# A change to a kernel

A Trainium2 kernel in raw Bass. Each change is traced through the code before it is run; then its result is given, and at the end why.

## The inputs

From the reference program:

~~~python
kernel_name = 'mk_flamingo_gated_d2_seqx_r8_b8f67b'
~~~

The reference program's inputs, by name, type and shape:

~~~text
x: float32 [4, 256, 256]
ctx_2048: float32 [4, 1601, 256]
g_xattn: float32 [2]
g_ffn: float32 [2]
L0_xattn_ln_w: float32 [256]
L0_xattn_ln_b: float32 [256]
L0_xattn_wq: float32 [2048, 256]
L0_xattn_wq_scale: float32 []
L0_xattn_q_in_scale: float32 [256]
L0_xattn_wqx: float32 [2048, 256]
L0_xattn_wqx_scale: float32 []
L0_xattn_qx_in_scale: float32 [256]
L0_xattn_wk: float32 [1024, 256]
L0_xattn_wk_scale: float32 []
L0_xattn_k_in_scale: float32 [256]
L0_xattn_wv: float32 [1024, 256]
L0_xattn_wv_scale: float32 []
L0_xattn_v_in_scale: float32 [256]
L0_xattn_w_kv_x: float32 [2048, 256]
L0_xattn_qln_w: float32 [128]
L0_xattn_qln_b: float32 [128]
L0_xattn_kln_w: float32 [128]
L0_xattn_kln_b: float32 [128]
L0_xattn_qxln_w: float32 [128]
L0_xattn_qxln_b: float32 [128]
L0_xattn_kxln_w: float32 [128]
L0_xattn_kxln_b: float32 [128]
L0_xattn_wproj: float32 [256, 4096]
L0_xattn_proj_w_scale: float32 []
L0_xattn_proj_in_scale: float32 []
L0_xattn_proj_smooth: float32 [4096]
L0_ffn_Wg: float32 [8, 256]
L0_ffn_W1: float32 [8, 128, 256]
L0_ffn_W2: float32 [8, 256, 128]
L0_ffn_W3: float32 [8, 128, 256]
L0_ffn_bias: float32 [8]
L1_xattn_Wq: float32 [256, 256]
L1_xattn_Wk: float32 [256, 256]
L1_xattn_Wv: float32 [256, 256]
L1_ffn_pweight: float32 [256, 256, 4]
L1_ffn_nweight: float32 [256, 256, 4]
L1_ffn_exps: float32 [4]
L1_ffn_bexps: float32 [4]
L1_ffn_mask_weight: float32 [4]
L1_ffn_scale: float32 [1]
L1_ffn_pbias: float32 [256, 4]
L1_ffn_nbias: float32 [256, 4]
L1_ffn_biasscale: float32 [1]
~~~

## The kernel

This version passes the check below. Parts that the changes do not touch are left out, as marked.

~~~python
import itertools
from contextlib import ExitStack
import concourse.bass as bass
from concourse import mybir
# ... lines 5 to 10 stand in the diff
P = 128
B, S, H = 4, 256, 256
SC = 1601
IC = H // P
NT = B * S // P
TB = S // P
D = 128
G = 8
HPG = 2
NQ = TB * HPG
KT = (SC + P - 1) // P
TAIL = SC - (KT - 1) * P
NGB = G * B
SELFC = KT * P
PCOLS = SELFC + S
KC = SC + S
KCOLS = KC + 2
KTILES = KT + TB
HALVES = ((0, 1024), (1024, PCOLS))
WCOLS = 2 * HPG * D + 4 * D
CQ, CQX, CK, CKX, CV, CVX = 0, 256, 512, 640, 768, 896
STAGE = 2 * IC * SC + 4 * IC * S
FF, NE = 128, 8
EH = NE // 2
NH1, D1 = 32, 8
HQ, R = NH1 // 4, 4 * D1
VC = D1 + 1
NBITS = 4
FP8_MAX = 448.0
EPS5, EPS6 = 1e-5, 1e-6
ROUND_F8 = 1.5 * 2.0 ** 20
LEAST_BITS, ROUND_BITS = 0x3C80, 0x0A40
ROUND_INT = 1.5 * 2.0 ** 23
NCH = 2 * G * HPG
WIDE = 8 * H
THREE = ((0, 0), (0, 1), (1, 0))
SQG = 4
SQC = (KC + P - 1) // P
SQW = P * SQC // SQG
RSC = KC + 15
BEFORE = 2 * STAGE + 2 * IC * WCOLS + 2 * SQG * SQW + 2 * SQW + 3 * 1024 + 2 * 2 * NQ * P + 2 * KCOLS + 2 * KTILES * D + 388
REST = (B - 1) * S
COLS = ["ln_w", "ln_b", "s_q", "s_qx", "s_k", "s_v"]
DCOLS = ["qln_w", "qln_b", "qxln_w", "qxln_b", "kxln_w", "kxln_b", "kln_w", "kln_b"]
SCAL = ["wq", "wqx", "wk", "wv", "pw", "pin", "gx0", "gx1", "gf0", "gf1", "scale", "bscale"]
KINDS = (("q", "wq", CQ, 256), ("qx", "wqx", CQX, 256), ("k", "wk", CK, 128), ("v", "wv", CV, 128))
QX, K, Q, V = (CQX, 256, 1), (CK, 128, 2), (CQ, 256, 0), (CV, 128, 3)
KX = (CKX, 128, None)
SEMS = """
x_in x_rest const_in w_in0 w_in1 ctx_in0 ctx_in1 ctx_in2 w_out wq_out ctx_out xq_out0 xq_out1
ident_zero ident_done mhalf_done w_sum w_cent gate_tanh consts_ready
ln_stats ln_aggr ln_eps ln_rs ln_out xw_turned xw_done
w_hi w_hi_pool w_lo_dve w_lo_pool ctx_hi ctx_lo_dve ctx_lo_pool
xq_scaled xq_step xq_added xq_done
ld_k ld_q ld_v ld_xq rs_row rs_in0 rs_in1
pa_full k_sq k_bias k_lo sums_out sums_in kr_pow v_hi v_lo st_done mv_done rs_pow nm_done normed
q_hi q_t32 q_lo pw_in pw_last pw_hi pw_lo acc_done
bank_full mm negmax exp_s sum_read p_pad p_hi p_lo s_hi s_lo
pt0_in0 pt0_in1 pt1_in0 pt1_in1 tv_done pv_free clipped y_exp y_mag y_add yq_done
wp_in0 wp_in1 wp_hi wp_lo proj_added
fw_tanh fw_coef fw_step
ffn_in ln2_turned ln2_hi ln2_lo ln2_x32 gate_full gate_exp rank_done route_step
# ... lines 73 to 79 stand in the diff
class Mem:
    pass
def w_view(t, c0):
    if c0 < CK:
        at, width, c = 2 * 2 * IC * D, 2 * HPG * D, c0
    elif c0 < CV:
        at, width, c = 0, 2 * D, c0 - CK
    else:
        at, width, c = 2 * 2 * IC * D + 2 * IC * 2 * HPG * D, 2 * D, c0 - CV
    return t[:, at:at + 2 * IC * width].rearrange("p (a i c) -> p a i c", a=2, i=IC)[:, :, :, c:]
def build(nc, A, out):
    m = Mem()
    whole = ExitStack()
    with whole:
        s = {n: whole.enter_context(nc.semaphore(n)) for n in SEMS}
        m.A, m.out = A, out
        m.w_split = nc.dram_tensor("w_split", (G, P, 2 * IC * WCOLS), BF16, kind="Internal").ap()
        m.context_d = nc.dram_tensor("context_d", (B, P, 2 * IC * SC), BF16, kind="Internal").ap()
        m.inputs_d = nc.dram_tensor("inputs_d", (B, P, 4 * IC * S), BF16, kind="Internal").ap()
        m.rs_d = nc.dram_tensor("rs_d", (2, P, SQC), F32, kind="Internal").ap()
        allocate(nc, m, whole)
        block = whole.enter_context(nc.Block())
        block.sync(lambda e: sp_program(e, m, s))
        block.gpsimd(lambda e: pool_program(e, m, s))
        block.vector(lambda e: dve_program(e, m, s))
        block.scalar(lambda e: act_program(e, m, s))
        block.tensor(lambda e: pe_program(e, m, s))
def allocate(nc, m, whole):
    def sb(ctx, name, shape, dt):
        return ctx.enter_context(nc.sbuf_tensor(name, shape, dt))
    def ps(name, shape, dt):
        return whole.enter_context(nc.psum_tensor(name, shape, dt))
    m.x = sb(whole, "x", [P, NT, H], F32)
    m.ident = sb(whole, "ident", [P, P], F32)
    m.mhalf = sb(whole, "mhalf", [P, 64], F32)
    m.cols = sb(whole, "cols", [P, len(COLS) * IC], F32)
    m.dcols = sb(whole, "dcols", [P, len(DCOLS)], F32)
    m.scal = sb(whole, "scal", [P, len(SCAL)], F32)
    m.gate = sb(whole, "gate", [P, 4], F32)
    m.rank = sb(whole, "rank", [P, NT, NE], F32)
    m.ones = sb(whole, "ones", [P, R], F32)
    m.wg = sb(whole, "wg", [P, IC, NE], F32)
    m.brow = sb(whole, "brow", [P, NE], F32)
    m.rsmc = sb(whole, "rsmc", [P, 2 * G * HPG], F32)
    m.st = sb(whole, "st", [P, NT, 6], F32)
    m.mv = sb(whole, "mv", [P, NT, 2], F32)
    m.rs = sb(whole, "rs", [P, NT], F32)
    m.l1_ffn_w = sb(whole, "l1_ffn_w", [P, 2, IC, H], BF16)
    m.l1_ffn_b = sb(whole, "l1_ffn_b", [P, H], F32)
    m.xr = sb(whole, "xr", [P, IC, REST], F32)
    m.ex = sb(whole, "ex", [P, IC, S], BF16)
    m.y32 = sb(whole, "y32", [P, IC, S], F32)
    m.xq = [sb(whole, f"xq{i}", [P, IC, S], BF16) for i in range(4)]
    m.score = ps("score", [P, 4 * 512], F32)
    m.tbs = ps("tb", [P, 2 * 512], F32)
    m.tb = [m.tbs[:, i * 512:(i + 1) * 512] for i in range(2)]
    m.pv = ps("pv", [P, 512], F32)
    m.pa = ps("pa", [P, 512], F32)
    with ExitStack() as attn:
        m.acc = sb(attn, "acc", [P, NT, H], F32)
        m.smc = sb(attn, "smc", [P, 2 * G * HPG], F32)
        m.wsum = [sb(attn, f"wsum{i}", [P, IC, 2], F32) for i in range(2)]
        m.rin = sb(attn, "rin", [P, 4 * IC], F32)
        m.win = sb(attn, "win", [P, 4 * IC], F32)
        with ExitStack() as c:
            sb(c, "free_start", [P, BEFORE], BF16)
            m.wf = [sb(c, "wf0", [P, IC, WCOLS], F32), None]
            sb(c, "free_keys", [P, 2 * 2 * NQ * P + 2 * KCOLS - 2 * IC * WCOLS], BF16)
            sb(c, "free_scores", [P, 2 * PCOLS], F32)
            m.cf = [sb(c, "cf0", [P, SC], F32), None]
            m.xn = sb(c, "xn", [P, NT, H], F32)
            sb(c, "free_values", [P, RSC + KTILES * D - SC - NT * H], F32)
            m.cf[1] = sb(c, "cf1", [P, SC], F32)
            sb(c, "free_prob", [P, PCOLS - SC], F32)
            sb(c, "free_prob1", [P, 2 * PCOLS], BF16)
            m.xw = sb(c, "xw", [P, IC, S], F32)
            sb(c, "free_turned", [P, IC, NT * P - S], F32)
            m.wf[1] = sb(c, "wf1", [P, IC, WCOLS], F32)
            m.wo = sb(c, "wo", [P, 2 * IC * WCOLS], BF16)
        with ExitStack() as c:
            m.stage = [sb(c, f"stage{i}", [P, STAGE], BF16) for i in range(2)]
            m.wsb = sb(c, "wsb", [P, 2 * IC * WCOLS], BF16)
            m.sq = sb(c, "sq", [P, SQG * SQW], F32)
            m.sqs = sb(c, "sqs", [P, SQW], F32)
            m.kn = [sb(c, f"kn{i}", [P, 512], F32) for i in range(2)]
            m.t32 = sb(c, "t32", [P, 512], F32)
            qt, kk, vv = [None, None], [None, None], [None, None]
            qt[0] = sb(c, "QT0", [P, 2, 2, NQ * P], BF16)
            kk[0] = sb(c, "KK0", [P, 2, KCOLS], BF16)
            vv[0] = sb(c, "VV0", [P, 2, KTILES, D], BF16)
            sb(c, "free_mid", [P, 194], F32)
            qt[1] = sb(c, "QT1", [P, 2, 2, NQ * P], BF16)
            kk[1] = sb(c, "KK1", [P, 2, KCOLS], BF16)
            m.S32 = [sb(c, f"S32_{i}", [P, PCOLS], F32) for i in range(2)]
            m.rsb = [m.x[:, :, :].rearrange("p t d -> p (t d)")[:, 0:RSC], sb(c, "rsb1", [P, RSC], F32)[:, :]]
            vv[1] = sb(c, "VV1", [P, 2, KTILES, D], BF16)
            m.QT, m.KK, m.VV = qt, kk, vv
            m.PB = [sb(c, f"PB{i}", [P, 2 * PCOLS], BF16) for i in range(2)]
            m.PT = [sb(c, f"PT{i}", [P, 2 * KTILES, 2 * P], BF16) for i in range(2)]
            m.catq = [sb(c, f"catq{i}", [P, 2 * NQ * P], BF16) for i in range(2)]
            m.wpr = sb(c, "wpr", [P, 2 * HPG * H], F32)
            m.wpb = sb(c, "wpb", [P, 2, 2 * HPG * H], BF16)
            m.ast = [sb(c, f"a_st{i}", [P, 4, 6], F32) for i in range(2)]
            m.amv = [sb(c, f"a_mv{i}", [P, 4, 2], F32) for i in range(2)]
            m.ars = [sb(c, f"a_rs{i}", [P, 4], F32) for i in range(2)]
            m.anm = [sb(c, f"a_nm{i}", [P, 4], F32) for i in range(2)]
            m.ssc = sb(c, "ssc", [P, SQC], F32)
            m.rr = sb(c, "rr", [P, SQC], F32)
            m.mxp = [sb(c, f"mxp{i}", [P, 1], F32) for i in range(2)]
            m.mx = [sb(c, f"mx{i}", [P, 2], F32) for i in range(2)]
            m.nmx = [sb(c, f"nmx{i}", [P, 2], F32) for i in range(2)]
            m.sums = [sb(c, f"sums{i}", [P, 2], F32) for i in range(2)]
            m.rsum = [sb(c, f"rsum{i}", [P, 2], F32) for i in range(2)]
            m.yq = [sb(c, f"yq{i}", [P, 512], BF16) for i in range(2)]
            m.ye = sb(c, "ye", [P, 512], BF16)
            m.ym = [sb(c, f"ym{i}", [P, 512], BF16) for i in range(2)]
            m.yt = sb(c, "yt", [P, 512], F32)
            m.rawh = sb(c, "rawh", [P, IC, 512], F32)[:, :, :]
        m.woh = flat(m.acc[:, NT // 2:, :]).bitcast(BF16)
        with ExitStack() as c:
            m.raw = [sb(c, f"raw{i}", [P, WIDE], F32) for i in range(2)]
            sb(c, "free_stage0", [P, STAGE - 4 * WIDE], BF16)
            m.w13 = sb(c, "w13", [P, 2, 2, IC, NE * FF], BF16)
            sb(c, "free_stage1", [P, STAGE - 4 * WIDE], BF16)
            m.w2 = sb(c, "w2", [P, 2, NE, H], BF16)
            m.f_xn = sb(c, "f_xn", [P, NT, H], F32)
            m.f_xT = sb(c, "f_xT", [P, 2, IC, NT * P], BF16)
            m.f_x32 = sb(c, "f_x32", [P, IC, NT * P], F32)
            m.route = {n: sb(c, "r_" + n, [P, NT, NE], F32) for n in (
                "ex", "sig", "s1", "eq", "key", "oh", "oh2", "ew")}
            m.route["rank"] = m.rank
            m.r_mx = sb(c, "r_mx", [P, NT], F32)
            m.f_th = [sb(c, f"f_th{i}", [P, 512], F32) for i in range(2)]
            m.f_g = [sb(c, f"f_g{i}", [P, 512], F32) for i in range(2)]
            sb(c, "free_small", [P, 3 * NE], F32)
            m.f_gT = [m.raw[0][:, :].bitcast(BF16)[:, i * 1024:(i + 1) * 1024].rearrange("p (a c) -> p a c", a=2)
                      for i in range(2)]
            m.w1 = sb(c, "l1_w", [P, 2, IC, 3 * H], BF16)
            stg = [sb(c, "l1_ctx0", [P, IC, 2, SC], BF16), None]
            qb = [sb(c, "QB0", [P, HQ, S], BF16), None]
            kt = [sb(c, "KT1_0", [P, HQ, KT * P], BF16), None]
            v1 = [sb(c, "V1_0", [P, KT, NH1, VC], F32), None]
            m.l1_xn = sb(c, "l1_xn", [P, TB, H], F32)
            m.l1_xT = sb(c, "l1_xT", [P, 2, IC, P], BF16)
            m.l1_st = sb(c, "l1_st", [P, TB, 6], F32)
# ... lines 225 to 230 stand in the diff
            m.l1_stack = [sb(c, f"l1_stack{i}", [P, NH1, 4, D1], BF16) for i in range(2)]
            m.praw = [sb(c, f"praw{i}", [P, WIDE], F32) for i in range(2)]
            m.b_pb = sb(c, "b_pb", [P, H, NBITS], F32)
            m.b_nb = sb(c, "b_nb", [P, H, NBITS], F32)
            m.b_bits = sb(c, "b_bits", [P, 3, NBITS], F32)
            m.b_w32 = sb(c, "b_w32", [P, IC, H], F32)
            m.b_coef = sb(c, "b_coef", [P, NBITS], F32)
            m.g_xn = sb(c, "g_xn", [P, TB, H], F32)
            m.g_xT = sb(c, "g_xT", [P, 2, IC, TB * P], BF16)
            m.OS = [sb(c, f"l1_O{i}", [P, S], F32) for i in range(2)]
            m.den = sb(c, "l1_den", [P, TB, 4], F32)
            m.att = sb(c, "l1_att", [P, TB, 4, D1], F32)
        with ExitStack() as c:
            stg[1] = sb(c, "l1_ctx1", [P, IC, 2, SC], BF16)
            qb[1] = sb(c, "QB1", [P, HQ, S], BF16)
            kt[1] = sb(c, "KT1_1", [P, HQ, KT * P], BF16)
            v1[1] = sb(c, "V1_1", [P, KT, NH1, VC], F32)
            m.P1 = [sb(c, f"P1_{i}", [P, 4 * S], F32) for i in range(4)]
        m.stg, m.QB, m.KT1, m.V1 = stg, qb, kt, v1
def col(m, n, ic):
    at = COLS.index(n) * IC + ic
    return m.cols[:, at:at + 1]
def dcol(m, n):
    return m.dcols[:, DCOLS.index(n):DCOLS.index(n) + 1]
def sc(m, n):
    return m.scal[:, SCAL.index(n):SCAL.index(n) + 1]
def flat(t):
    return t.rearrange("p a b -> p (a b)")
QUANT = (1, 2, 0, 3)
SCALES_AT = {11: (8,), 12: (9, 10), 13: (11,), 16: (12,), 17: (13,), 18: (14,), 19: (15,)}
STARTS_AT = {(11, "B"): 8, (12, "B"): 9, (13, "A"): 10, (13, "D"): 11, (16, "B"): 12, (17, "B"): 13, (18, "B"): 14, (19, "B"): 15}
ENDS_AT = {(12, "A"): 8, (12, "D"): 9, (13, "B"): 10, (14, "A"): 11, (17, "A"): 12, (18, "A"): 13, (19, "A"): 14, (20, "A"): 15}
ROUNDS_OUT = {13: (8, 9), 14: (10, 11), 18: (12,), 19: (13,), 20: (14,), 21: (15,)}
def raw_weights(m, g, c0, width):
    if g < 2:
        return m.wf[g][:, :, c0:c0 + width]
    return m.rawh[:, :, c0 % 512:c0 % 512 + width]
def split_weights(m, g, c0, width):
    if g == 0:
        return w_view(m.wsb, c0)[:, :, :, 0:width]
    if g == 1:
        return w_view(m.wo, c0)[:, :, :, 0:width]
    if c0 < CK:
        return m.woh.rearrange("p (a i c) -> p a i c", a=2, i=IC)[:, :, :, c0:c0 + width]
    at = (c0 - CK) // 256 * 1024
    return m.woh[:, at:at + 1024].rearrange("p (a i c) -> p a i c", a=2, i=IC)[:, :, :, c0 % 256:c0 % 256 + width]
def parts_of(g):
    return (QX, K, Q, V) if g < 2 else (V, KX, K, QX, Q)
def wait_weights(e, s, g, c0):
    if g < 2:
        e.wait_ge(s[f"w_in{g}"], 16)
    else:
        e.wait_ge(s[f"w_in{int(c0 < CK)}"], 16 * g)
def wait_split(e, s, g, keys):
    e.wait_ge(s["w_hi"], parts_before(g + 1) if not keys else parts_before(g) + 6)
    e.wait_ge(s["w_hi_pool"], plain_before(g + 1))
    e.wait_ge(s["w_lo_dve"], parts_before(g + 1) if not keys else parts_before(g) + 6)
    e.wait_ge(s["w_lo_pool"], plain_before(g + 1))
def parts_before(g):
    return 8 * min(g, 2) + 10 * max(g - 2, 0)
def plain_before(g):
    return 4 * min(g, 2) + 2 * max(g - 2, 0)
def wait_stored(e, s, g, keys):
    if g > 2:
        e.wait_ge(s["wq_out"], 16 * (g - 2))
    if not keys:
        e.wait_ge(s["w_out"], 32 * g)
PIECES = ((0, 0, SC), (1, 0, 801), (1, 801, SC))
def ctx_half(m, b, ic):
    o = 2 * ic * SC
    return m.stage[b % 2][:, o:o + 2 * SC].rearrange("p (a s) -> p a s", a=2)
def ctx_piece(m, b, i):
    ic, a, z = PIECES[i]
    if i == 0:
        raw = m.stage[b % 2][:, 2 * SC:4 * SC].bitcast(F32)
    elif i == 1:
        raw = m.rawh.rearrange("p i c -> p (i c)")[:, 0:z - a]
    elif b == 2:
        raw = flat(m.acc[:, NT // 2:, :])[:, 0:z - a]
    else:
# ... lines 311 to 317 left out
    at = 2 * IC * SC + QUANT[j % 4] * IC * S
# ... lines 319 to 371 left out
    at = QUANT[j % 4] * IC * S
# ... lines 373 to 390 left out
def pool_layernorm(e, m, s, k, eps, a=0, b=NT):
    e.wait_ge(s["ln_aggr"], k + 1)
    e.tensor_scalar(m.rs[:, a:b], m.mv[:, a:b, 1], eps, None, ALU.add).then_inc(s["ln_eps"], 1)
    e.wait_ge(s["ln_eps"], k + 1)
    e.tensor_tensor(m.rs[:, a:b], m.rs[:, a:b], m.mhalf[:, 0:b - a], ALU.pow).then_inc(s["ln_rs"], 1)
def pool_both_norms(e, m, s, k, a, b):
    e.wait_ge(s["ln_aggr"], k + 1)
    e.tensor_scalar(m.rs[:, a:b], m.mv[:, a:b, 1], 1.0 + EPS5, EPS5 * EPS5, ALU.mult, ALU.add).then_inc(s["ln_eps"], 1)
    e.wait_ge(s["ln_eps"], k + 1)
    e.tensor_tensor(m.rs[:, a:b], m.rs[:, a:b], m.mhalf[:, 0:b - a], ALU.pow).then_inc(s["ln_rs"], 1)
# ... lines 401 to 424 left out
def pool_prologue(e, m, s):
    e.memset(m.mhalf[:, :], -0.5).then_inc(s["mhalf_done"], 1)
# ... lines 427 to 431 left out
    for k in range(NE):
        i = e.memset(m.rank[:, :, k:k + 1], float(NE - k))
# ... lines 434 to 459 left out
def dve_sum_weights(e, m, s, g):
    keys = raw_weights(m, g, CK, 2 * D)
    wait_weights(e, s, g, CK)
    for ic in range(IC):
        i = e.tensor_reduce(m.wsum[g % 2][:, ic, :], keys[:, ic, :].rearrange("p (k d) -> p k d", k=2), AX.X, ALU.add)
    i.then_inc(s["w_sum"], 1)
def dve_centre_weights(e, m, s, g):
    e.wait_ge(s["w_sum"], g + 1)
    for ic in range(IC):
        keys = raw_weights(m, g, CK, 2 * D)[:, ic, :].rearrange("p (k d) -> p k d", k=2)
        i = e.scalar_tensor_tensor(keys, m.wsum[g % 2][:, ic, :].unsqueeze(2).broadcast_to([P, 2, D]), -1.0 / D, keys,
                                   ALU.mult, ALU.add)
# ... lines 472 to 487 left out
def dve_round_start(e, m, s, j):
    y, ex = quantised(m, j), m.ex[:, :, :].bitcast(I16)
# ... lines 490 to 494 left out
    e.tensor_scalar(ex, y.bitcast(I16), 0x7F80, None, ALU.bitwise_and).then_inc(s["xq_step"], 1)
    e.wait_ge(s["xq_step"], 3 * j + 2)
    e.tensor_scalar(ex, ex, LEAST_BITS, ROUND_BITS, ALU.max, ALU.add).then_inc(s["xq_step"], 1)
def dve_round_add(e, m, s, j):
    e.wait_ge(s["xq_step"], 3 * j + 3)
    e.tensor_tensor(m.y32[:, :, :], quantised(m, j), m.ex[:, :, :], ALU.add).then_inc(s["xq_added"], 1)
# ... lines 501 to 507 left out
def dve_norm_weighted(e, m, s, rest, ic):
    width = REST if rest else S
    at = TB * P * IC + ic * REST if rest else ic * S
    e.wait_ge(s["xw_turned"], IC * (rest + 1))
    e.tensor_scalar((m.xr if rest else m.xw)[:, ic, :], m.score[:, at:at + width], col(m, "ln_w", ic), col(m, "ln_b", ic),
                    ALU.mult, ALU.add).then_inc(s["xw_done"], 1)
# ... lines 514 to 520 left out
        at = COLS.index("s_" + kind) * IC
# ... lines 522 to 561 left out
        at = slice(k * D, (k + 1) * D)
# ... lines 563 to 569 left out
        at = slice(k * D, (k + 1) * D)
# ... lines 571 to 592 left out
    at = SCAL.index("gx0")
# ... lines 594 to 628 left out
CHUNKS = [(1, t, P) for t in range(KT - 1)] + [(1, KTILES - 1, TAIL)] + [(0, KT - 1 + t, P) for t in range(TB)]
# ... lines 630 to 644 left out
    at = ORDER.index(what)
# ... lines 646 to 664 left out
    at = SLOT[what] - 3
    if it >= NGB:
        it, at = it - 1, SLOT["PR"]
    elif at < 0:
        it, at = it - 1, at + len(SLOTS)
# ... lines 670 to 673 left out
    before = SLOTS[at][-1]
# ... lines 675 to 686 left out
def sp_attention(e, m, s):
# ... lines 688 to 706 left out
    def row_out(it):
# ... lines 708 to 712 left out
        e.dma_start(m.rs_d[it % 2], m.rr[:, :]).then_inc(s["rs_row"], 16)
# ... lines 714 to 787 left out
def pool_attention(e, m, s):
    def query_norm(it, i):
# ... lines 790 to 794 left out
        e.tensor_scalar(m.ars[i][:, :], m.amv[i][:, :, 1], EPS5, 1.0, ALU.add, ALU.mult).then_inc(s["rs_pow"], 1)
        e.wait_ge(s["rs_pow"], 2 * c + 1)
        e.tensor_tensor(m.ars[i][:, :], m.ars[i][:, :], m.mhalf[:, 0:4], ALU.pow).then_inc(s["rs_pow"], 1)
# ... lines 798 to 810 left out
    def key_norm(it):
# ... lines 812 to 816 left out
        e.tensor_tensor(m.rr[:, :], m.ssc[:, :], m.mhalf[:, 0:SQC], ALU.pow).then_inc(s["kr_pow"], 1)
# ... lines 818 to 836 left out
    def add_magnitudes(k):
# ... lines 838 to 842 left out
        e.tensor_tensor(m.yt[:, :], m.yq[k % 2][:, :], m.ym[k % 2][:, :], ALU.add).then_inc(s["y_add"], 1)
# ... lines 844 to 892 left out
    if (it, at) in ENDS_AT:
        dve_round_add(e, m, s, ENDS_AT[it, at])
        dve_round_end(e, m, s, ENDS_AT[it, at])
    if (it, at) in STARTS_AT:
        dve_round_start(e, m, s, STARTS_AT[it, at])
def dve_attention(e, m, s):
    def keys_low(it, i):
# ... lines 900 to 905 left out
        if i == 3:
            if it < 2:
                bias, hi, lo = m.dcols[:, 5:8:2], kk[:, 0, SC::KC - SC + 1], kk[:, 1, SC::KC - SC + 1]
                e.tensor_scalar(hi, bias, float(D) ** -0.5, None, ALU.mult).then_inc(s["k_bias"], 1)
                e.wait_ge(s["k_bias"], it + 1)
                e.scalar_tensor_tensor(lo, bias, float(D) ** -0.5, hi, ALU.mult, ALU.subtract)
# ... lines 912 to 946 left out
    def projected(i):
# ... lines 948 to 954 left out
        else:
            e.wait_ge(s["acc_done"], i)
            e.tensor_tensor(acc, bank[:, :], acc, ALU.add).then_inc(s["acc_done"], 1)
# ... lines 958 to 961 left out
        a, b, at, key = ((0, 1024, 0, 0), (1024, SC, 1024, 1024), (SELF0, SELF0 + S, SELFC, SC))[piece]
# ... lines 963 to 976 left out
    def offset(n):
# ... lines 978 to 983 left out
        for kind in range(2):
            c, top = m.score[:, BIAS[kind]:BIAS[kind] + 1], m.mx[par][:, kind:kind + 1]
            i = e.scalar_tensor_tensor(m.nmx[par][:, kind:kind + 1], top, c, c, ALU.add, ALU.subtract, reverse1=True)
# ... lines 987 to 1014 left out
    def exponents(k):
# ... lines 1016 to 1021 left out
        e.tensor_scalar(m.ye[:, :].bitcast(I16), y[:, :].bitcast(I16), 0x7F80, None,
                        ALU.bitwise_and).then_inc(s["y_exp"], 1)
        e.wait_ge(s["y_exp"], k + 1)
        e.tensor_scalar(m.ym[k % 2][:, :].bitcast(I16), m.ye[:, :].bitcast(I16), LEAST_BITS, ROUND_BITS, ALU.max,
                        ALU.add).then_inc(s["y_mag"], 1)
# ... lines 1027 to 1316 left out
def pe_attention(e, m, s):
# ... lines 1318 to 1447 left out
        for kind, a, b, at in parts:
# ... lines 1449 to 1452 left out
    def times_v(k, h):
# ... lines 1454 to 1463 left out
        for c in range(*HALF_CHUNKS[h]):
            kind, t, rows = CHUNKS[c]
            at = kind * 256
            first, last = (0, 12) if kind else (13, 14)
            for r, (v, a) in enumerate(((0, 0), (0, 1), (1, 0))):
                i = e.matmul(m.pv[:, at:at + 256], vv[0:rows, v, t, :], m.PT[k % 2][0:rows, turned(c, a), :],
# ... lines 1470 to 1544 left out
    at = slice(part * WIDE // 2, (part + 1) * WIDE // 2)
# ... lines 1546 to 1569 left out
def dve_add_projected(e, m, s, part):
# ... lines 1571 to 1574 left out
    e.scalar_tensor_tensor(flat(m.x[:, a:b, :]), flat(m.acc[:, a:b, :]), m.gate[:, 0:1], flat(m.x[:, a:b, :]), ALU.mult,
                           ALU.add).then_inc(s["proj_added"], 1)
# ... lines 1577 to 1617 left out
def dve_router(e, m, s, part, stage):
# ... lines 1619 to 1634 left out
    if stage == 0:
        e.wait_ge(s["ffn_in"], 32)
        e.wait_ge(s["gate_exp"], part + 1)
        then(e.tensor_scalar(t["ex"], t["ex"], 1.0, None, ALU.add))
        then(e.reciprocal(t["sig"], t["ex"]))
        then(e.tensor_tensor(t["s1"], t["sig"], m.brow[:, :].unsqueeze(1).broadcast_to([P, b - a, NE]), ALU.add))
    elif stage == 1:
        e.wait_ge(s["rank_done"], 1)
        find("oh")
        then(e.scalar_tensor_tensor(t["s1"], t["oh"], -1e30, t["s1"], ALU.mult, ALU.add))
    elif stage == 2:
        find("oh2")
    else:
        then(e.tensor_tensor(t["oh"], t["oh"], t["oh2"], ALU.add))
        then(e.tensor_tensor(t["oh"], t["oh"], t["sig"], ALU.mult))
        then(e.tensor_reduce(mx, t["oh"], AX.X, ALU.add))
# ... lines 1651 to 1701 left out
def dve_up(e, m, s, n):
# ... lines 1703 to 1706 left out
    e.scalar_tensor_tensor(th[:, :], th[:, :], 1.0, h1, ALU.add, ALU.mult).then_inc(s["f_mid"], 1)
# ... lines 1708 to 1720 left out
def dve_down(e, m, s, n):
# ... lines 1722 to 1725 left out
    e.scalar_tensor_tensor(m.x[:, t, :], m.pv[:, 0:H], m.gate[:, 2:3], m.x[:, t, :], ALU.mult,
                           ALU.add).then_inc(s["f_added"], 1)
def pool_feed_forward(e, m, s):
    e.memset(m.V1[0][:, :, :, D1:D1 + 1], 1.0).then_inc(s["l1_ones"], 1)
# ... lines 1730 to 1734 left out
def dve_feed_forward(e, m, s):
# ... lines 1736 to 1753 left out
    e.memset(m.pv[:, :], 0.0).then_inc(s["l1_pv0"], 1)
def act_feed_forward(e, m, s):
    for n in range(1, FFN_STEPS):
# ... lines 1757 to 1764 left out
        if n in (8, 9):
            i = n - 8
            e.wait_ge(s["praw_in"], 16 * (i + 1))
# ... lines 1768 to 1798 left out
        if first <= n < first + len(parts):
            out.append((parts[n - first], c))
        if n == first + len(parts) + 4:
            out.append(("stack", c))
    return out
def prepared(n):
    b, u = n // L1T, n % L1T
    out = [(what, b, c) for what, c in l1_slots(u + L1T)] if 0 < b < B else []
    if b + 1 < B:
        out += [(what, b + 1, c) for what, c in l1_slots(u)]
    for what, at, first in (("norm_start", 40, 0), ("norm_end", 45, 1)):
        if u == at and b + 2 < B:
            out.append((what, b + 2, 0))
        if n == first:
            out.append((what, 1, 0))
    return out
THREE_FROM = 12
def probabilities(m, n, half):
    i = n % 2 if n < THREE_FROM else (n - THREE_FROM) % 3
    return m.P1[2 * i + half] if i < 2 else m.praw[1][:, half * 4 * S:(half + 1) * 4 * S]
def score_bank(m, k):
    return m.tbs[:, :] if k % 3 == 2 else m.score[:, (k % 3) * 1024:(k % 3 + 1) * 1024]
def ffn_slots(n):
    order = sorted(range(L1C), key=lambda c: place(0, c))
    out = []
    if n == 5:
        out.append(("norm_start", 0))
    if n == 6:
        out.append(("norm_end", 0))
    if EARLY_KEYS - 1 <= n < EARLY_KEYS - 1 + TB:
        out.append(("turn_x", n - EARLY_KEYS + 1))
    if n < L1C:
        out += [(what, order[n]) for what in PARTS]
    if 2 <= n < 2 + L1C:
        out.append(("stack", order[n - 2]))
    return out
FFN_STEPS = L1C + 3
EARLY_KEYS = 8
def place(b, c):
    if b == 0:
        return EARLY_KEYS + c if c < TB else c - TB if c - TB < EARLY_KEYS else c
    return L1C * b + c
def l1_rows(c):
    return TAIL if c == L1C - 1 else P
def x_bank(m, b):
    return m.pa if b else m.tb[1]
def sp_layer1(e, m, s):
    e.wait_ge(s["acc_done"], NGB)
    e.dma_start(m.praw[0][:, :], m.A["pweight"].rearrange("p a b c -> p (a b c)")).then_inc(s["praw_in"], 16)
    e.wait_ge(s["praw_in"], 16)
    e.dma_start(m.praw[1][:, :], m.A["nweight"].rearrange("p a b c -> p (a b c)")).then_inc(s["praw_in"], 16)
    e.dma_start(flat(m.b_pb[:, :, :]), m.A["pbias"].partition_broadcast(P)).then_inc(s["const_in"], 16)
    e.dma_start(flat(m.b_nb[:, :, :]), m.A["nbias"].partition_broadcast(P)).then_inc(s["const_in"], 16)
    e.dma_start(flat(m.b_bits[:, :, :]), m.A["bits"].partition_broadcast(P)).then_inc(s["const_in"], 16)
    for k in range(L1C):
        sp_turn_stack(e, m, s, 0, next(c for c in range(L1C) if place(0, c) == k))
    e.wait_ge(s["f_added"], NT)
    load_l1_context(e, m, s, 1)
    e.wait_ge(s["l1_pa"], L1C)
    load_l1_context(e, m, s, 2)
    for b in range(1, B):
        for c in range(L1C):
            sp_turn_stack(e, m, s, b, c)
        if b + 2 < B:
            e.wait_ge(s["l1_pa"], L1C * (b + 1))
            load_l1_context(e, m, s, b + 2)
    for b in range(B):
        sp_last(e, m, s, b)
    e.wait_ge(s["out_done"], 16 * NT)
def stacks_turned(k):
    return k // 2 + 1
def sp_turn_stack(e, m, s, b, c):
    p, k = b % 2, place(b, c)
    e.wait_ge(s["stack_up"], k + 1)
    if b >= 2 and c == 0:
        e.wait_ge(s["l1_s"], 2 * L1T * (b - 1))
    out = m.QB[p][:, :, c * P:(c + 1) * P] if c < TB else m.KT1[p][:, :, (c - TB) * P:(c - TB + 1) * P]
    e.dma_start_transpose(out, m.l1_stack[k % 2][:, :, :, :].rearrange("p h s d -> p (h s d)")).then_inc(
        s[f"stack_in{k % 2}"], 16)
def sp_last(e, m, s, b):
# ... lines 1879 to 1884 stand in the diff
        e.tensor_scalar(m.l1_rs[:, :], m.l1_mv[:, :, 1], EPS5, None, ALU.add).then_inc(s["xrs_eps"], 1)
        e.wait_ge(s["xrs_eps"], b + 1)
# ... lines 1887 to 1897 stand in the diff
    for n in range(B * L1T):
        b, u = n // L1T, n % L1T
        for what, made, c in prepared(n):
            pool_prepare(e, m, s, made, what, c)
        for done in range(B - 1):
            if b == B - 1 and u == last_turns(done)[0]:
                pool_last(e, m, s, done)
    pool_last(e, m, s, B - 1)
def dve_prepare(e, m, s, b, what, c):
    p, k, rows = b % 2, place(b, c), l1_rows(c)
    kn = m.l1_kn[k % 3]
    heads = kn[0:rows, :].rearrange("p (h d) -> p h d", d=D1)
    if what == "norm_start":
        e.wait_ge(s["f_added"], TB * (b + 1))
        for t in range(TB):
            i = e.bn_stats(m.l1_st[:, t, :], m.x[:, TB * b + t, :])
        i.then_inc(s["xst_done"], 1)
        e.wait_ge(s["xst_done"], b + 1)
        for t in range(TB):
            i = e.bn_aggr(m.l1_mv[:, t, :], m.l1_st[:, t, :])
        i.then_inc(s["xmv_done"], 1)
    elif what == "norm_end":
        e.wait_ge(s["xrs_done"], b + 1)
        e.wait_ge(s["xmv_done"], b + 1)
        if b:
            e.wait_ge(s["xt_full"], TB * b)
        for t in range(TB):
            i = e.tensor_scalar(m.l1_xn[:, t, :], m.x[:, TB * b + t, :], m.l1_mv[:, t, 0:1], m.l1_rs[:, t:t + 1],
                                ALU.subtract, ALU.mult)
        i.then_inc(s["xn_done"], 1)
    elif what == "turn_x":
        e.wait_ge(s["xT_hi"], TB * b + c + 1)
        e.tensor_tensor(m.l1_xT[:, 1, :, :].rearrange("p i t -> p (i t)"), x_bank(m, b)[:, 0:IC * P],
                        m.l1_xT[:, 0, :, :].rearrange("p i t -> p (i t)"), ALU.subtract).then_inc(s["xT_lo"], 1)
    elif what == "product":
        if b:
            product_out(e, m, s, b, c)
        e.wait_ge(s["l1_kn"], k + 1)
        e.tensor_tensor(m.l1_sq[0:rows, :], kn[0:rows, :], kn[0:rows, :], ALU.mult).then_inc(s["l1_sq"], 1)
        e.wait_ge(s["l1_sq"], k + 1)
        if k >= 3:
            e.wait_ge(s["l1_rr0"], k - 2)
        e.tensor_reduce(m.l1_ss[k % 3][0:rows, :], m.l1_sq[0:rows, :].rearrange("p (h d) -> p h d", d=D1),
                        AX.X, ALU.add).then_inc(s["l1_ss"], 1)
    elif what == "stack":
        st = m.l1_stack[k % 2]
        twice = heads.unsqueeze(2).broadcast_to([rows, NH1, 2, D1])
        if c >= TB:
            part = [st[0:rows, :, 0:2, :], st[0:rows, :, 2:4, :]]
        else:
            part = [st[0:rows, :, 0::2, :], st[0:rows, :, 1::2, :]]
        e.wait_ge(s["l1_rr"], k + 1)
        e.tensor_tensor(heads, heads, m.l1_rr[k % 3][0:rows, :].unsqueeze(2).broadcast_to([rows, NH1, D1]),
                        ALU.mult).then_inc(s["l1_hd"], 1)
        e.wait_ge(s["l1_hd"], k + 1)
        if k >= 2:
            e.wait_ge(s[f"stack_in{k % 2}"], 16 * stacks_turned(k - 2))
        e.tensor_copy(part[0], twice).then_inc(s["l1_s0"], 1)
        e.wait_ge(s["l1_s0"], k + 1)
        e.tensor_tensor(part[1], twice, part[0], ALU.subtract).then_inc(s["stack_up"], 1)
def dve_ffn_weights(e, m, s, k):
    bits, coef, raw, pb, bias = m.b_bits, m.b_coef, m.praw[0], m.b_pb, m.l1_ffn_b
    top = float(2 ** NBITS - 1)
    if k == 0:
        e.wait_ge(s["fw_coef"], 1)
        e.tensor_scalar(coef[:, :], coef[:, :], 1.0, None, ALU.add).then_inc(s["fw_step"], 1)
        e.wait_ge(s["fw_step"], 1)
        e.reciprocal(coef[:, :], coef[:, :]).then_inc(s["fw_step"], 1)
        e.wait_ge(s["fw_step"], 2)
        e.tensor_tensor(coef[:, :], coef[:, :], bits[:, 0, :], ALU.mult).then_inc(s["fw_step"], 1)
        e.wait_ge(s["fw_step"], 3)
        e.tensor_scalar(coef[:, :], coef[:, :], sc(m, "scale"), 0.5, ALU.mult, ALU.mult).then_inc(s["fw_step"], 1)
    elif k == 1:
        e.wait_ge(s["fw_tanh"], 2)
        e.tensor_tensor(raw[:, :], raw[:, :], m.praw[1][:, :], ALU.subtract).then_inc(s["fw_step"], 1)
    elif k == 2:
        soft = raw[:, :].rearrange("p (w n) -> p w n", n=NBITS)
        e.wait_ge(s["fw_step"], 5)
        e.tensor_tensor(soft, soft, coef[:, :].unsqueeze(1).broadcast_to([P, IC * H, NBITS]),
                        ALU.mult).then_inc(s["fw_step"], 1)
    elif k == 3:
        e.wait_ge(s["fw_step"], 6)
        e.tensor_reduce(flat(m.b_w32[:, :, :]), raw[:, :].rearrange("p (w n) -> p w n", n=NBITS), AX.X,
                        ALU.add).then_inc(s["fw_step"], 1)
# ... lines 1982 to 1993 left out
    elif k == 7:
        e.wait_ge(s["fw_step"], 10)
        e.tensor_reduce(bias[:, :], pb[:, :, :], AX.X, ALU.add).then_inc(s["fw_step"], 1)
    elif k == 8:
# ... lines 1998 to 2000 left out
        e.tensor_scalar(bias[:, :], bias[:, :], top, ROUND_INT, ALU.mult, ALU.add).then_inc(s["fw_step"], 1)
# ... lines 2002 to 2011 left out
def dve_last(e, m, s, b, what):
# ... lines 2013 to 2030 left out
    else:
# ... lines 2032 to 2034 left out
        e.scalar_tensor_tensor(m.x[:, n, :], product_bank(m, b, t), m.gate[:, 3:4], m.x[:, n, :], ALU.mult,
                               ALU.add).then_inc(s["last_mul"], 1)
        e.wait_ge(s["last_mul"], n + 1)
        e.tensor_tensor(m.x[:, n, :], m.x[:, n, :], m.l1_ffn_b[:, :], ALU.add).then_inc(s["last_add"], 1)
# ... lines 2039 to 2056 left out
def dve_layer1(e, m, s):
# ... lines 2058 to 2063 left out
    def third(b, hq):
# ... lines 2065 to 2068 left out
        e.reciprocal(m.den[:, :, :], v[:, :, :, D1]).then_inc(s["l1_den"], 1)
        e.wait_ge(s["l1_den"], h + 1)
        e.tensor_tensor(m.att[:, :, :, :], v[:, :, :, 0:D1],
                        m.den[:, :, :].unsqueeze(3).broadcast_to([P, TB, 4, D1]), ALU.mult).then_inc(s["l1_att"], 1)
        e.wait_ge(s["l1_att"], h + 1)
        e.scalar_tensor_tensor(xs, m.att[:, :, :, :].rearrange("p t h d -> p t (h d)"), m.gate[:, 1:2], xs, ALU.mult,
                               ALU.add).then_inc(s["l1_added"], 1)
# ... lines 2076 to 2092 left out
def product_out(e, m, s, b, c):
    copy = e.copy if b == 0 else e.tensor_copy
    k, rows = place(b, c), l1_rows(c)
    e.wait_ge(s["l1_pa"], k + 1)
    if k >= 3:
        e.wait_ge(s["stack_up"], k - 2)
    copy(m.l1_kn[k % 3][0:rows, :], m.pa[0:rows, 0:H]).then_inc(s["l1_kn"], 1)
    if c >= TB:
# ... lines 2101 to 2104 left out
        copy(m.V1[b % 2][0:rows, c - TB, :, 0:D1], m.pa[0:rows, H:2 * H].rearrange(
            "p (h d) -> p h d", d=D1)).then_inc(s["l1_v"], 1)
def act_prepare(e, m, s, b, what, c):
    if what == "turn_x":
        q = TB * b + c
        e.wait_ge(s["xt_full"], q + 1)
        if q:
            e.wait_ge(s["l1_pa"], place((q - 1) // TB, (q - 1) % TB) + 1)
# ... lines 2113 to 2115 left out
def act_layer1(e, m, s):
    def exponentials(b, u, half):
# ... lines 2118 to 2127 left out
        if u % L1U < L1U - 1:
            e.activation(pr[:, :], bank, ACT.Exp, scale=float(D1) ** -0.5).then_inc(s["l1_exp"], 1)
        else:
            e.activation(pr[0:TAIL, :].rearrange("p (h t) -> p h t", h=2)[:, :, 0:S],
                         bank[0:TAIL, :].rearrange("p (h t) -> p h t", h=2)[:, :, 0:S], ACT.Exp,
                         scale=float(D1) ** -0.5).then_inc(s["l1_exp"], 1)
# ... lines 2134 to 2138 left out
def pe_prepare(e, m, s, b, what, c):
    p, k, rows = b % 2, place(b, c), l1_rows(c)
    if what == "turn_x":
        e.wait_ge(s["xn_done"], b + 1)
        if c and b:
            e.wait_ge(s["l1_kn"], place(b, c - 1) + 1)
# ... lines 2145 to 2148 left out
        elif b == 1:
            e.wait_ge(s["l1_v"], KT)
# ... lines 2151 to 2156 left out
    elif what in PARTS:
        if what == "begin":
# ... lines 2159 to 2161 left out
            elif b == 0 and c == 0:
                e.wait_ge(s["l1_v"], EARLY_KEYS)
            elif b == 0 and c > TB and k != EARLY_KEYS + TB:
                e.wait_ge(s["l1_v"], c - TB)
            elif b and c >= TB:
                if c % 2:
                    e.wait_ge(s["l1_v"], KT * b + c - TB)
                else:
                    e.wait_ge(s["l1_att"], HQ * (b - 1) + c // 2)
            elif not b:
                e.wait_ge(s["l1_kn"], k)
# ... lines 2173 to 2181 left out
        for n_ in steps:
# ... lines 2183 to 2185 left out
            else:
                t = c - TB
                i = e.matmul(m.pa[0:rows, :], m.stg[p][:, ic, a, t * P:t * P + rows], m.w1[:, w, ic, H:3 * H],
                             start=(n_ == 0), stop=(n_ == 5))
        if what == "product":
            i.then_inc(s["l1_pa"], 1)
def pe_layer1(e, m, s):
    def scores(b, u, half):
# ... lines 2194 to 2208 left out
        for tt in range(2):
            t = 2 * (u % L1U) + tt
            if t < KT:
                rows = P if t < KT - 1 else TAIL
                for j in (2 * half, 2 * half + 1):
                    at = (j % 2) * 512 + tt * S
                    r = e.matmul(bank[0:rows, at:at + S], m.KT1[p][j * R:(j + 1) * R, hq, t * P:t * P + rows],
                                 m.QB[p][j * R:(j + 1) * R, hq, :], start=True, stop=True)
        r.then_inc(s["l1_s"], 1)
    def times_v(b, u, tt):
# ... lines 2219 to 2222 left out
        rows = P if t < KT - 1 else TAIL
        if tt == 0:
            e.wait_ge(s["l1_exp"], 2 * n + 2)
        if u < L1U:
            e.wait_ge(s["l1_v"], KT * b + t + 1)
        if t == 0:
            h = HQ * b + hq
            e.wait_ge(s["l1_os"], h) if h else e.wait_ge(s["l1_pv0"], 1)
        for j in range(4):
            at = (2 * (j % 2) + tt) * S
            r = e.matmul(m.pv[j * R:j * R + VC, 0:S], m.V1[p][0:rows, t, 4 * hq + j, :],
                         probabilities(m, n, j // 2)[0:rows, at:at + S], start=(t == 0), stop=(t == KT - 1),
# ... lines 2235 to 2237 left out
    def third(b, hq):
# ... lines 2239 to 2244 left out
        elif hq == HQ - 1:
            e.wait_ge(s["l1_v"], KT * (b + 2))
        elif hq == 0:
            e.wait_ge(s["l1_kn"], place(b + 1, 1) + 1)
        else:
            e.wait_ge(s["l1_v"], KT * (b + 1) + 2 * hq + 2 - TB)
# ... lines 2251 to 2351 left out
~~~

## The check

Each version is built for the chip and then run in the instruction-level simulator with its race detector on. The run must end, and the outputs must be finite and agree with the reference within bounds. A version can fail by a data race, a semaphore race, a deadlock, NaN or inf, wrong values, a read of memory that it has not written, or a refusal by the build. The simulator fills memory that was never written with NaN and refuses most reads of bytes that still belong to an earlier tile.

## Change 1, to the kernel above

~~~diff
--- before.py
+++ after.py
@@ -5,6 +5,7 @@
 F32 = mybir.dt.float32
 BF16 = mybir.dt.bfloat16
 I16 = mybir.dt.int16
+I32 = mybir.dt.int32
 ALU = mybir.AluOpType
 ACT = mybir.ActivationFunctionType
 AX = mybir.AxisListType
@@ -73,7 +74,7 @@
 up_full f_tanh f_mid f_act f_gate f_turned g_hi g_lo down_full f_added
 l1w_hi l1w_lo l1_ones
 xst_done xmv_done xrs_eps xrs_done xn_done xt_full xT_hi xT_lo
-l1_pa l1_kn l1_sq l1_ss l1_rr0 l1_rr l1_pv0 praw_in   l1_v l1_hd l1_s0 stack_up
+l1_pa l1_kn l1_sq l1_ss l1_rr0 l1_rr l1_newton l1_pv0 praw_in   l1_v l1_hd l1_s0 stack_up
 stack_in0 stack_in1 l1_s l1_exp l1_pv l1_os l1_ot l1_den l1_att l1_added
 last_turned last_hi last_lo last_full last_mul last_add out_done
 """.split()
@@ -225,6 +226,8 @@
             m.l1_mv = sb(c, "l1_mv", [P, TB, 2], F32)
             m.l1_rs = sb(c, "l1_rs", [P, TB], F32)
             m.l1_sq = sb(c, "l1_sq", [P, H], F32)
+            m.l1_nx = sb(c, "l1_nx", [P, NH1], F32)
+            m.l1_na = sb(c, "l1_na", [P, NH1], F32)
             m.l1_ss = [sb(c, f"l1_ss{i}", [P, NH1], F32) for i in range(3)]
             m.l1_rr = [sb(c, f"l1_rr{i}", [P, NH1], F32) for i in range(3)]
             m.l1_kn = [sb(c, f"l1_kn{i}", [P, H], F32) for i in range(3)]
@@ -1879,6 +1882,27 @@
     for t in range(TB * b, TB * (b + 1)):
         e.wait_ge(s["last_add"], t + 1)
         e.dma_start(m.out[t * P:(t + 1) * P, :], m.x[:, t, :]).then_inc(s["out_done"], 16)
+GUESS = float(0x5F3759DF)
+NEWTON = 3
+NORM_STEPS = 1 + 4 * NEWTON
+def pool_inverse_root(e, m, s, k, rows):
+    x, y, a = m.l1_nx[0:rows, :], m.l1_rr[k % 3][0:rows, :], m.l1_na[0:rows, :]
+    at = (NORM_STEPS - 1) * k
+    e.wait_ge(s["l1_rr"], k)
+    e.tensor_scalar(x, m.l1_ss[k % 3][0:rows, :], 1.0 / D1, EPS6, ALU.mult, ALU.add).then_inc(s["l1_rr0"], 1)
+    e.wait_ge(s["l1_rr0"], k + 1)
+    if k >= 3:
+        e.wait_ge(s["l1_hd"], k - 2)
+    e.tensor_scalar(y.bitcast(I32), x.bitcast(I32), -0.5, GUESS, ALU.mult, ALU.add).then_inc(s["l1_newton"], 1)
+    for i in range(NEWTON):
+        e.wait_ge(s["l1_newton"], at + 4 * i + 1)
+        e.tensor_tensor(a, y, y, ALU.mult).then_inc(s["l1_newton"], 1)
+        e.wait_ge(s["l1_newton"], at + 4 * i + 2)
+        e.tensor_tensor(a, a, x, ALU.mult).then_inc(s["l1_newton"], 1)
+        e.wait_ge(s["l1_newton"], at + 4 * i + 3)
+        e.tensor_scalar(a, a, -0.5, 1.5, ALU.mult, ALU.add).then_inc(s["l1_newton"], 1)
+        e.wait_ge(s["l1_newton"], at + 4 * i + 4)
+        e.tensor_tensor(y, y, a, ALU.mult).then_inc(s["l1_rr" if i == NEWTON - 1 else "l1_newton"], 1)
 def pool_prepare(e, m, s, b, what, c):
     if what == "norm_start":
         e.wait_ge(s["xmv_done"], b + 1)
@@ -1887,11 +1911,8 @@
         e.tensor_tensor(m.l1_rs[:, :], m.l1_rs[:, :], m.mhalf[:, 0:TB], ALU.pow).then_inc(s["xrs_done"], 1)
     elif what == "product":
         k, rows = place(b, c), l1_rows(c)
-        ss, rr = m.l1_ss[k % 3][0:rows, :], m.l1_rr[k % 3][0:rows, :]
         e.wait_ge(s["l1_ss"], k + 1)
-        e.tensor_scalar(rr, ss, 1.0 / D1, EPS6, ALU.mult, ALU.add).then_inc(s["l1_rr0"], 1)
-        e.wait_ge(s["l1_rr0"], k + 1)
-        e.tensor_tensor(rr, rr, m.mhalf[0:rows, 0:NH1], ALU.pow).then_inc(s["l1_rr"], 1)
+        pool_inverse_root(e, m, s, k, rows)
 def pool_layer1(e, m, s):
     e.wait_ge(s["f_added"], NT)
     e.memset(m.V1[1][:, :, :, D1:D1 + 1], 1.0).then_inc(s["l1_ones"], 1)
~~~

### Trace

1. The diff, hunk by hunk.
- Hunk 1: adds the name `I32`.
- Hunk 2: adds the semaphore `l1_newton` to `SEMS`.
- Hunk 3: adds SBUF tensors `l1_nx` and `l1_na`, each [128, 32] fp32, ahead of `l1_ss`, `l1_rr`, `l1_kn`, `l1_stack`, `praw` and the rest of that scope.
- Hunk 4: adds `pool_inverse_root`, a GpSimd sequence over `x = l1_nx`, `y = l1_rr[k % 3]`, `a = l1_na`, with semaphores `l1_rr`, `l1_rr0`, `l1_hd`, `l1_newton`.
- Hunk 5: removes the `tensor_scalar` and `pow` pair with its wait on `l1_rr0`, and calls the new function after `wait_ge(l1_ss, k + 1)`.

2. Counts of `l1_newton`. `NORM_STEPS` = 13, so `at = 12 * k`. One call increments once for the guess, four times in rounds 0 and 1, three times in round 2 (the last multiply goes to `l1_rr`): 1 + 4 + 4 + 3 = 12. For k = 0 the waits are 1..4, 5..8, 9..12. The guess gives 1, `y*y` waits on 1, and the last `y*a` waits on 12, set by the third instruction of round 2. For k = 1, `at` = 12 and the first wait is 13, the new guess. With KT = 13 and TB = 2, `place` and `l1_rows` imply L1C = 15 and 60 calls. For k = 59, `at` = 708 and the last wait is 720. Each wait names exactly the instruction before it.

3. Do the calls come in order of k? `at` assumes so. For b = 0, `ffn_slots` sorts by `place(0, c)`, so k = n. For b > 0, k = 15b + c. The schedule `l1_slots` is mostly left out. The printed waits `l1_ss >= k + 1`, `l1_rr0 >= k + 1` and DVE's `l1_rr >= k + 1` are counters that identify a slot only in that order, and the change adds no other ordering assumption.

4. `l1_rr0` and `l1_rr` totals. Each still rises once per call. `wait_ge(l1_rr, k)` at k = 0 is met at once; at k = 1 it needs the last multiply of call 0, earlier in the Pool stream. DVE's `wait_ge(l1_rr0, k - 2)` guards the rewrite of `l1_ss[k % 3]`, and the instruction that reads `l1_ss` is still the one that increments `l1_rr0`. That guard keeps its meaning.

5. Reuse of `x` and `a` across calls. Can call k overwrite `x` while call k - 1 reads it? The last read of `x` is `tensor_tensor(a, a, x)` in round 2, chained through `l1_newton` to the last multiply, which increments `l1_rr` to k. `wait_ge(l1_rr, k)` precedes the write of `x`. The last read of `a` is that same multiply, and the new write of `a` comes after waits later in the stream. The Trainium skill, GPSIMD Engine Reference, warns that consecutive Pool instructions are no barrier between cores; here every dependent pair has a semaphore wait.

6. Inside one call. `y*y` writes `a` in round 1 after the wait on `at + 5`, set by the `y*a` that read `a`. The `y*a` write of `y` follows the reads of `y` by three chained waits. `x` is written before `l1_rr0 >= k + 1` and read after it. For the tail, TAIL = 1601 - 1536 = 65; `x`, `y` and `a` all use rows 0:65, each written before it is read. No unwritten row is touched.

7. Rewrite of `l1_rr[k % 3]`. The previous reader is DVE's `tensor_tensor(heads, heads, l1_rr...)` for k - 3, which increments `l1_hd` to k - 2. `wait_ge(l1_hd, k - 2)` stands directly before the guess write: k = 3 waits on 1, k = 59 on 57.

8. Can that new wait close a cycle? Pool call k already waits on `l1_ss >= k + 1`, from DVE's "product" for k. That needs `l1_kn >= k + 1`, and `product_out` waits on `stack_up >= k - 2` before its copy. `stack_up` for k - 3 follows `l1_hd` for k - 3 on DVE through waits. So `l1_hd >= k - 2` already holds on arrival, and no cycle arises. The longer Pool sequence changes timing only.

9. Semaphores and space. The printed list gains one name among roughly 140; the skill's overview gives 256 per core, and the Trainium skill does not say how many the builder leaves free. SBUF grows by 256 bytes per partition in the feed-forward scope. The total is not formed here.

10. Aliasing after the shift. Tensors from `l1_ss` to `att` move up 256 bytes over the attention scope's bytes. Is the new overlap ordered? The `praw` DMAs and the constants are behind `wait_ge(acc_done, NGB)`, the last accumulation of attention. `l1_nx` is first written behind `l1_ss >= 1`, deep in the feed-forward phase. The last scope (`stg[1]`, `QB1`, `KT1_1`, `V1_1`, `P1`) starts at the same base and does not move. Its bytes: 12808 + 4096 + 26624 + 14976 + 16384 = 74888. The feed-forward scope before the insertion: `raw` 16384, plus two fillers of (8452 - 8192) * 2 = 520, `w13` 16384, `w2` 8192, `f_xn` 8192, `f_xT` 8192, `f_x32` 8192, route 2048, `f_th` and `f_g` 8192 give about 76800, before `w1` and later tensors. The insertion lies above 74888, so nothing shifted overlaps the last scope.

11. Legality of the guess. `tensor_scalar` on GpSimd reads int32 SBUF, multiplies by -0.5, adds a float and writes int32. No PSUM operand, alignment 4 bytes, same size bitcast. The GPSIMD page states that the ordinary elementwise path computes in fp32, with exact integer add only for a `TENSOR_TENSOR` add. Whether the build accepts float immediates on int32 operands on this engine, the Trainium skill does not say; this stays an open risk.

12. Values. For x = 1.0 the bits are 1065353216; 1597463007 - 532676608 = 1064786399 = 0x3F7759DF, about 0.966. At 2^30 fp32 spacing is 64 to 128, a relative shift of about 1e-5 in the guess, harmless. For x = 1e-6 the bits are near 8.98e8 and the guess near 1.15e9, below 2^31, positive and finite. The iteration y(1.5 - 0.5 x y²) takes an error of 3.4e-2 to 1.8e-3, 4.6e-6, then fp32 rounding. x = ss/8 + 1e-6 matches the removed formula, so the result equals x^-0.5 to rounding.

13. Weighing. No race, cycle, unwritten read or numeric fault follows from the printed lines. The riskiest new access is the guess write into `l1_rr[k % 3]`, closed by `wait_ge(l1_hd, k - 2)`. Open risks, in order: a build refusal of the int32 `tensor_scalar` on GpSimd, then SBUF space. The forecast is a pass.

Verdict before the run: it passes the check (chance of passing: 77 in 100).

### Result

The version passed the check.

## Why change 1 passed

A near version read memory that it had not written, or went out of bounds:

~~~text
RuntimeError: Attempt to read data for sbuf tensor l1_rr0 (id: 142) accessed memory that's potentially conflicting with
  - PT0 (line 109, 
~~~

From that version to this one:

~~~diff
--- before.py
+++ after.py
@@ -6,4 +6,5 @@
 BF16 = mybir.dt.bfloat16
 I16 = mybir.dt.int16
+I32 = mybir.dt.int32
 ALU = mybir.AluOpType
 ACT = mybir.ActivationFunctionType
@@ -1882,5 +1883,5 @@
         e.wait_ge(s["last_add"], t + 1)
         e.dma_start(m.out[t * P:(t + 1) * P, :], m.x[:, t, :]).then_inc(s["out_done"], 16)
-GUESS = float(0x5F37)
+GUESS = float(0x5F3759DF)
 NEWTON = 3
 NORM_STEPS = 1 + 4 * NEWTON
@@ -1888,6 +1889,4 @@
     x, y, a = m.l1_nx[0:rows, :], m.l1_rr[k % 3][0:rows, :], m.l1_na[0:rows, :]
     at = (NORM_STEPS - 1) * k
-    def high(t):
-        return t.bitcast(I16).rearrange("p (h w) -> p h w", w=2)[:, :, 1]
     e.wait_ge(s["l1_rr"], k)
     e.tensor_scalar(x, m.l1_ss[k % 3][0:rows, :], 1.0 / D1, EPS6, ALU.mult, ALU.add).then_inc(s["l1_rr0"], 1)
@@ -1895,5 +1894,5 @@
     if k >= 3:
         e.wait_ge(s["l1_hd"], k - 2)
-    e.tensor_scalar(high(y), high(x), -0.5, GUESS, ALU.mult, ALU.add).then_inc(s["l1_newton"], 1)
+    e.tensor_scalar(y.bitcast(I32), x.bitcast(I32), -0.5, GUESS, ALU.mult, ALU.add).then_inc(s["l1_newton"], 1)
     for i in range(NEWTON):
         e.wait_ge(s["l1_newton"], at + 4 * i + 1)
~~~

The exposed place is the first read of `y = m.l1_rr[k % 3]` in `pool_inverse_root`. That tensor lies over bytes of the attention scope, and `e.tensor_tensor(a, y, y, ALU.mult)` reads all 4 bytes of each element. Its only earlier writer at k = 0 is the guess.

Here the guess is `e.tensor_scalar(y.bitcast(I32), x.bitcast(I32), -0.5, GUESS, ...)`. It writes whole words, 32 per partition, on rows `0:rows`, and the wait on `l1_newton` at `at + 1` orders the read after it.

The near version wrote `high(y)`, index 1 of each I16 pair, so only 2 of 4 bytes. The low halves of tensor `l1_rr0` still belonged to an earlier tensor, `PT0` in the message. The message does not name the reader; it is likely `y*y` at k = 0. The rule comes from the check and the message: most reads of bytes still owned by an earlier tile are refused. Before the change, a full fp32 `tensor_scalar` into `rr` covered those bytes.

On a chip, stale low halves would move the guess by under 2^-7 relative, which three rounds would likely absorb (not run). The simulator pass settles nothing about int32 `tensor_scalar` on the chip's GpSimd.

The trace in hindsight. Steps 6 and 11 decided it: `y` is written before it is read, by a "same size bitcast". Step 13 ranked the `l1_hd` wait above this byte coverage.

Step 9 is false in "roughly 140": the list holds 155 names, 156 after the change. Step 10 is false in "deep in the feed-forward phase": `ffn_slots` places k = 0 at step n = 0.

Steps 2 and 3 inferred L1C = 15 and the call order for b > 0 from printed lines that use them; the definition of `L1C` and most of `l1_slots` are left out. Step 10 assumed stack-like allocation, and the ordering against attention's readers is not printed.

The result settles build acceptance of the int32 guess, SBUF space and the semaphore count.

To carry over. When a change first writes a tensor through a bitcast view and then reads it at full width, check that the view covers every byte of each element read, above all where the tensor lies over an earlier scope's bytes.
